# A change to a kernel

A Trainium2 kernel in raw Bass for eight cores. Each change is traced through the code before it is run; then its result is given, and at the end why.

## The inputs

From the reference program:

~~~python
kernel_name = 'mk_conv_preact_d1_conv_nchw192_9b1ea6'
_drawn_inputs = setup_inputs
def setup_inputs(seed: int = 0):
    np.random.seed(seed)
    _w = jnp.asarray
    def _rec_inputs():
        import jax
        import jax.numpy as jnp
        _gk = jax.random.key(seed)
        x = -0.0002221 + 1 * jax.random.normal(jax.random.fold_in(_gk, 1), (2, 192, 256, 256), jnp.float32)
        return x
    x = _rec_inputs()
    def _L0_conv_setup():
        import jax, jax.numpy as jnp
        import numpy as np
        DIM = 192
        HEADS = 8
        EPS = 1e-12
        def _l2norm(t):
            n = jnp.sqrt(jnp.sum(t * t, axis=-1, keepdims=True))
            return t / jnp.maximum(n, EPS)
        key = jax.random.key(seed)
        k1, k2, k3, k4 = jax.random.split(key, 4)
        b, c, h, w = (2, DIM, 256, 256)
        x = jax.random.normal(k1, (b, c, h, w), dtype=jnp.float32)
        qkv_w = jax.random.normal(k2, (3 * c, c), dtype=jnp.float32) * (1.0 / np.sqrt(c))
        dw_w = jax.random.normal(k3, (3 * c, 1, 3, 3), dtype=jnp.float32) * (1.0 / 3.0)
        proj_w = jax.random.normal(k4, (c, c), dtype=jnp.float32) * (1.0 / np.sqrt(c))
        temperature = jnp.ones((HEADS, 1, 1), dtype=jnp.float32)
        return {'x': x, 'qkv_w': qkv_w, 'dw_w': dw_w, 'proj_w': proj_w, 'temperature': temperature}
    _L0_conv_all = _L0_conv_setup()
    _L0_conv_in = {k: v for k, v in _L0_conv_all.items() if k in ('qkv_w', 'dw_w', 'proj_w', 'temperature', )}
    del _L0_conv_all
    return {
        "x": x,
        "L0_conv_qkv_w": _L0_conv_in["qkv_w"],
        "L0_conv_dw_w": _L0_conv_in["dw_w"],
        "L0_conv_proj_w": _L0_conv_in["proj_w"],
        "L0_conv_temperature": _L0_conv_in["temperature"],
    }
def setup_inputs(seed=0):
    import zlib
    import numpy as np
    out = dict(_drawn_inputs(seed))
    spreads = {'L0_conv_temperature': (1.0, 0.2)}
    factors = {}
    for name, (base, spread) in spreads.items():
        noise = np.random.default_rng([zlib.crc32(name.encode()), seed]).standard_normal(out[name].shape)
        drawn = base * np.exp(spread * noise) if base else spread * noise
        out[name] = jnp.asarray(drawn.astype(out[name].dtype))
    for name, factor in factors.items():
        out[name] = (out[name] * factor).astype(out[name].dtype)
    return out
~~~

## The kernel

This version passes the check below. Parts that the changes do not touch are left out, as marked.

~~~python
from contextlib import ExitStack
import numpy as np
from concourse import mybir
ALU = mybir.AluOpType
ACT = mybir.ActivationFunctionType
F32 = mybir.dt.float32
AX_X = mybir.AxisListType.X
CORES = 8
P = 128
BATCH, C, H, W = 2, 192, 256, 256
HEADS, HC = 8, 24
CHUNKS = 8
ROWS1 = H // CHUNKS
ROW_GROUPS, CHUNK_GROUPS = 2, 2
ROWS2 = ROWS1 // ROW_GROUPS
OWN = CHUNKS // CHUNK_GROUPS
REST = C - P
SETS1, SETS2 = ROWS1 + 2, ROWS2 + 2
# ... lines 19 to 22 left out
EXTRA = GROUP - HC
OUT_COLS = W + W // 2
LATE_HEADS = [6, 7, 4, 5]
HALF_HEADS = {"rest": [6, 7, 6, 7], "extra": [4, 5, 4, 5]}
GROUPS = 32
GN_EPS, NORM_EPS = 1e-5, 1e-12
BN = 512
GN_ROWS = 16
GN_CHUNK = GN_ROWS * W
# ... lines 32 to 37 stand in the diff
DMA = 16
TAPS = [(dy, dx) for dy in range(3) for dx in range(3)]
LAST = len(TAPS) - 1
CHUNK_HALVES, ROW_PAIRS = "own chunks, others", "even rows, odd rows"
TILES = {"k0": (8, C, None), "q0": (4, 0, None), "k_rest": (4, C + P, CHUNK_HALVES), "q_rest": (4, P, ROW_PAIRS),
         "v0": (8, 2 * C, None), "v_rest": (4, 2 * C + P, CHUNK_HALVES)}
NAMES = list(TILES)
SLOTS = {name: n for name, (n, _, _) in TILES.items()}
STAGE1, STAGE2 = NAMES[:4], NAMES[4:]
FIRST_SLOT = {name: sum(SLOTS[m] for m in NAMES[:i]) for i, name in enumerate(NAMES)}
ALL_SLOTS = sum(SLOTS.values())
QK_SLOTS = sum(SLOTS[m] for m in STAGE1)
USED_BY = {"k0": "v0", "q0": "v_rest"}
# ... lines 51 to 58 stand in the diff
    return tap_count(m, ROWS2 - 1, k) + half * (len(TAPS) - products(m, ROWS2 - 1))
def made(m, r, n):
    return sum(products(m, i) for i in range(r)) + n + 1
def added(m, r, n):
    return sum(products(m, i) - 1 for i in range(r) if products(m, i)) + n
U_RING = {"k0": 4, "q0": 4, "k_rest": 4, "q_rest": 2}
def u_schedule():
    def fills(g):
        tiles = STAGE2 if g >= SETS1 else ["q_rest"] + DVE_TILES if g % 2 else DVE_TILES
# ... lines 68 to 79 stand in the diff
    for r in range(ROWS1 + 1):
        if r:
            order += [(m, r - 1, j) for m in DVE_TILES for j in range(SLOTS[m] // 2)]
            if r % 2:
                order += [("row_pair", r - 1, 1)] + [("q_rest", r - 1, j) for j in range(2)]
        if r < ROWS1:
            if r % 2 == 0:
                order += [("row_pair", r, 0)]
            if r == 2:
                order += [("bias", 0, 0)]
    return order
def late_schedule():
    order = [("attn", 0, j) for j in range(4)]
# ... lines 93 to 98 stand in the diff
def attended_in(r):
    if r < 2:
        return []
    return [r - 2] if r < CAUGHT_UP else [r - 2, r - 1] if r == CAUGHT_UP else [r - 1]
def parted(r, fills):
    return [fills] if r == 2 else [fills[n:n + 2] for n in range(0, len(fills), 2)]
def conv_preact_core(nc, x_img, x_k, x_v, x_own, w_qkv_t, taps_in, proj_in, temperature, ident_in, group_avg_in, group_sel_in,
                     edge_mask_in, out):
# ... lines 107 to 112 stand in the diff
        return u_index[g, tile, SLOTS[tile] // 2 - 1] + 1
    def set_count(g):
        return max(n for f, n in u_index.items() if f[0] == g or f[:2] == (g + 1, "q_rest")) + 1
    def first_set(tile):
# ... lines 117 to 119 left out
    with ExitStack() as ctx:
        nc.disable_value_cache = True
        ctx.enter_context(nc.allow_non_contiguous_dma("norms of a few KB are permuted"))
        def sb(name, shape, dt=F32):
            return ctx.enter_context(nc.sbuf_tensor(name, shape, dt))
        def sem(name):
            return ctx.enter_context(nc.semaphore(name))
# ... lines 127 to 131 left out
        gn = sb("gn", [P, 16])
# ... lines 133 to 144 left out
        conv_mem = sb("conv_mem", [P, 36, W])
        group_avg = conv_mem[:, 34, 0:P]
# ... lines 147 to 152 left out
        product_mem = sb("product_mem", [P, 16, W])
# ... lines 154 to 159 left out
        conv = {"k0": two(0, 8) + [result_slots[:, 0:8]], "q0": two(16, 4) + [result_slots[:, 8:12]],
                "k_rest": two(24, 4) + [logits_mem[:, 0:4 * W].rearrange("p (s w) -> p s w", w=W)],
                "q_rest": [conv_mem[:, 32:36]] * 3,
                "v0": two(0, 8) + [conv_mem[:, 24:32], qk_mem[:, 2 * HEADS * W:].rearrange("p (s w) -> p s w", s=8)],
# ... lines 164 to 169 stand in the diff
            return conv[m][(r - 1) % 4] if r else conv[RING_OF[m]][(ROWS1 + r) % 3]
        k_t = qk_mem[:, 0:2 * C * CHUNKS].rearrange("p (x c s) -> p x c s", x=2, s=CHUNKS)
# ... lines 172 to 177 stand in the diff
        at_half = {"rest": at[:, CHUNKS:CHUNKS + OWN], "extra": at[:, CHUNKS + OWN:]}
        attended = [qk_mem[:, n * HEADS * W:(n + 1) * HEADS * W].rearrange("p (b w) -> p b w", b=4) for n in range(2)]
        proj = u_mem[:, u_start["k_rest"]:u_start["k_rest"] + HEADS * C].rearrange("p (h o) -> p h o", h=HEADS)
        v_extra = [u_mem[:, a:a + OWN * W].rearrange("p (s w) -> p s w", w=W)
                   for a in (u_start["k_rest"] + HEADS * C, u_start["k_rest"] + HEADS * C + OWN * W)]
        psum = ctx.enter_context(nc.psum_tensor("psum", [P, 8, BANK], F32))
        def small_bank(f):
            return psum[:, 2 + small_index[f] % 2, :]
        def late_bank(f):
            if f[:2] == ("projected", LAST_ROW) and f[2] >= 2:
                return psum[:, f[2] - 2, :]
            return psum[:, 2 + late_index[f] % LATE_BANKS, :]
# ... lines 190 to 196 stand in the diff
        product_made = {m: sem(f"product_made_{m}") for m in PRODUCTS}
        product_added = {m: sem(f"product_added_{m}") for m in PRODUCTS}
        taps_done = {m: sem(f"taps_done_{m}") for m in NAMES}
        small_ready, small_evac = sem("small_ready"), sem("small_evac")
        squared = sem("squared")
        scores_done = sem("scores_done")
        sums_ready, roots_ready, norms_ready, norm_step = sem("sums_ready"), sem("roots_ready"), sem("norms_ready"), sem("norm_step")
        norms_stored, scales_loaded = sem("norms_stored"), sem("scales_loaded")
        logits_ready, max_ready, exps_ready, soft_step, attn_ready = (sem("logits_ready"), sem("max_ready"), sem("exps_ready"),
                                                                     sem("soft_step"), sem("attn_ready"))
        proj_loaded, at_zeroed, attn_transposed = sem("proj_loaded"), sem("at_zeroed"), sem("attn_transposed")
        extra_copied, last_copied = [sem("extra_copied0"), sem("extra_copied1")], sem("last_copied")
        half_attended, attended_made, projected, late_evac = (sem("half_attended"), sem("attended_made"), sem("projected"),
                                                              sem("late_evac"))
        input_copied = sem("input_copied")
        out_stored = [sem("out_stored0"), sem("out_stored1")]
# ... lines 213 to 215 left out
        def used(engine, m, r):
            engine.wait_ge(small_ready, small_index[m, r, SLOTS[m] // 2 - 1 if m != "q_rest" else 1] + 1)
            engine.wait_ge(squared, squared_at[m, r, SLOTS[m] // 4 - 1])
        block = ctx.enter_context(nc.Block())
        @block.sync
        def _(sp):
            x_gn = x_img.rearrange("c h w -> (c h) w").rearrange("(p r) w -> p r w", p=P)
            def gn_load(k):
                r, n = GN_PARTS[k]
                sp.dma_start(gn_in[k % GN_RING][:, 0:n * W], x_gn[:, r:r + n, :]).then_inc(gn_loaded[k % GN_RING], DMA)
            def load_set(g):
                if g >= 2:
                    sp.wait_ge(u_ready, set_count(g - 2))
                source, t = (x_k, g) if g < SETS1 else (x_v, g - SETS1)
                sp.dma_start(x_ring[:, g % 2, :, :], source[:, t, :, :]).then_inc(x_loaded[g % 2], DMA)
            for k in range(GN_RING):
                gn_load(k)
            for k in range(GN_RING, len(GN_PARTS)):
                sp.wait_ge(gn_read, k - GN_RING + 1)
                gn_load(k)
            for tile, source in ((group_avg[:, :], group_avg_in), (group_sel[:, :, :], group_sel_in),
                                 (w_main[:, :], w_qkv_t[0:P, :]), (w_rest[0:REST, :], w_qkv_t[P:C, :]),
# ... lines 238 to 247 stand in the diff
                load_set(g)
                if g % 2 and 5 <= g < 5 + 2 * ROWS2:
                    copy_input((g - 5) // 2)
            def load_proj():
                sp.wait_ge(taps_done["k_rest"], tap_count("k_rest", ROWS1 - 1, LAST))
                sp.dma_start(proj, proj_in).then_inc(proj_loaded, DMA)
            v0_extra = [((GROUP * j + HC, OWN * half), REST * half + (EXTRA * j if j < 3 else GROUP)) for half in range(2) for j in range(4)]
            v_rest_extra = [((REST * half + GROUP * j + HC, 0), REST * half + GROUP + EXTRA * (j + 1)) for half in range(2) for j in range(2)]
            def copy_extra(r, tile, sources, copied, px=slice(0, W)):
                for rows, to in sources:
                    sp.dma_start(v_extra[r % 2][to:to + EXTRA, :, px],
                                 conv_of(tile, r)[rows[0]:rows[0] + EXTRA, rows[1]:rows[1] + OWN, px]).then_inc(copied, DMA)
            def gather_extra(r):
                if r >= 2:
                    sp.wait_ge(attended_made, 4 * (r - 1))
                sp.wait_ge(taps_done["v0"], tap_count("v0", r, LAST))
# ... lines 264 to 269 left out
                    sp.wait_ge(taps_done["v0"], half_taps("v0", e, LAST))
                    copy_extra(LAST_ROW, "v0", v0_extra, copied, slice(P * e, P * (e + 1)))
                    sp.wait_ge(taps_done["v_rest"], half_taps("v_rest", e, LAST))
                    copy_extra(LAST_ROW, "v_rest", v_rest_extra, copied, slice(P * e, P * (e + 1)))
            def store_norms():
                sp.wait_ge(norms_ready, 1)
                inv = nrm[:, 3]
                at = FIRST_SLOT
# ... lines 278 to 284 left out
                sp.dma_start(row_scale[:, :], q_norms.rearrange("(h c) s -> (c s) h", h=HEADS)).then_inc(scales_loaded, DMA)
                sp.wait_ge(small_ready, small_index["row_pair", ROWS1 - 2, 1] + 1)
                sp.dma_start(u_mem[0:LQ, u_start["q_rest"]:u_start["q_rest"] + HEADS * LK],
                             k_norms.rearrange("(o c) s -> o (c s)", o=1).partition_broadcast(LQ)).then_inc(scales_loaded, DMA)
# ... lines 289 to 298 left out
            for q in range(2):
                sp.wait_ge(out_stored[q], DMA * ROWS2 // 2)
        @block.gpsimd
# ... lines 302 to 308 stand in the diff
                        if n < PRODUCTS[m]:
                            add_product(m, r, n)
            def add_out(r):
                pool.wait_ge(late_evac, late_index["projected", r, 3] + (5 if r == LAST_ROW else 1))
                if r == 0:
                    pool.wait_ge(input_copied, DMA * ROWS2)
# ... lines 315 to 322 stand in the diff
                if r == 1:
                    pool.wait_ge(logits_ready, 1)
                    pool.memset(at, 0.0).then_inc(at_zeroed, 1)
# ... lines 326 to 329 left out
        def _(pe):
            pe.wait_ge(consts_loaded, CONSTS * DMA)
            pe.wait_ge(gn_dve, 1)
            pe.matmul(psum[:, 0, 0:2], group_avg[:, :], gn[:, 0:2], start=True, stop=True).then_inc(gn_pe, 1)
# ... lines 334 to 339 stand in the diff
                for i, m in enumerate(tiles, at):
                    n, col, halves = TILES[m]
                    rows, parts = (REST, 2) if halves else (P, 1)
                    for half in range(parts):
                        bias = bank[rows * half:rows * (half + 1), i:i + 1]
                        pe.matmul(bias, w_main[:, col:col + rows], gn_shift[:, 0:1], start=True, stop=False)
                        mm = pe.matmul(bias, w_rest[0:REST, col:col + rows], gn_shift[0:REST, 1:2], start=False, stop=True)
                return mm
            biases(STAGE1[:1], psum[:, 2, :]).then_inc(gn_pe, 1)
            seen = set()
            def first_conv(fills):
                for pair in (fills[n:n + 2] for n in range(0, len(fills), 2)):
                    last = []
                    for g, m, j in pair:
                        f = u_index[g, m, j]
# ... lines 355 to 364 stand in the diff
                            parts = [(bank[REST * half:REST * (half + 1)], REST, OWN * half + s, g) for half in range(2)]
                        elif halves == ROW_PAIRS:
                            parts = [(bank[REST * half:REST * (half + 1)], REST, s, g - 1 + half) for half in range(2)]
                        for to, width, s, x_set in parts:
                            pe.matmul(to, w_main[:, col:col + width], x_ring[:, x_set % 2, s:s + 3:2, :], start=True, stop=False)
                        last.append((parts, col))
                    for parts, col in last:
                        for to, width, s, x_set in parts:
                            rows, slot = slice(REST * (s % 2), REST * (s % 2 + 1)), CHUNKS + s // 2
                            mm = pe.matmul(to, w_rest[rows, col:col + width], x_ring[rows, x_set % 2, slot:slot + 2, :],
                                           start=False, stop=True)
                        mm.then_inc(u_ready, 1)
# ... lines 377 to 379 left out
            def convolve_row_pair(r, j):
# ... lines 381 to 385 left out
                for n in range(6):
                    ahead, dx = n // 3, n % 3
# ... lines 388 to 419 left out
            def by_pixels(r, fills):
# ... lines 421 to 429 left out
                first_conv(groups[4])
                if r % 2 == 0:
                    convolve_row_pair(r, 1)
                    to_pixels("q_rest", r, (0, 1))
# ... lines 434 to 442 stand in the diff
                    by_pixels(r - 1, step_fills1[r])
                else:
                    first_conv(step_fills1[0])
                if r == 0:
                    convolve_row_pair(r, 0)
                if r == 2:
                    free_small(("bias", 0, 0))
                    biases(STAGE2, small_bank(("bias", 0, 0))).then_inc(small_ready, 1)
# ... lines 451 to 453 left out
            def transpose_attn():
# ... lines 455 to 457 left out
                for j in range(4):
                    bank = late_bank(("attn", 0, j))
# ... lines 460 to 469 left out
            def attend_main(n):
                v0 = conv_of("v0", n)
# ... lines 472 to 480 left out
            def attend_half(n, phase):
# ... lines 482 to 487 left out
                for s in range(OWN):
                    for j in range(4):
                        part = "rest" if (j < 2) == (phase == 0) else "extra"
                        to = j if phase == 0 else (j + 2) % 4
# ... lines 492 to 496 left out
            def project(n):
                if n == 0:
                    pe.wait_ge(proj_loaded, DMA)
                order = [(h, j, half) for j in range(4) for half, h in enumerate((j, LATE_HEADS[j]))]
# ... lines 501 to 520 left out
            def attend_last(e):
                r, px, late = LAST_ROW, slice(P * e, P * (e + 1)), slice(W + P * e, W + P * (e + 1))
                v0, v_rest, extra = conv_of("v0", r), conv_of("v_rest", r), v_extra[r % 2]
                pe.wait_ge(taps_done["v0"], half_taps("v0", e, LAST))
# ... lines 525 to 530 left out
                pe.wait_ge(taps_done["v_rest"], half_taps("v_rest", e, LAST))
# ... lines 532 to 535 left out
                for phase in range(2):
                    if phase:
                        pe.wait_ge(half_attended, 4 * (r + 1 + e))
                    for s in range(OWN):
                        for j in range(4):
                            rest = (j < 2) == (phase == 0)
                            to = j if phase == 0 else (j + 2) % 4
# ... lines 543 to 547 left out
            def project_last(e):
                r = LAST_ROW
                order = [(h, j, half) for j in range(4) for half, h in enumerate((j, LATE_HEADS[j]))]
# ... lines 551 to 573 left out
            for r in range(1, ROWS2):
                parts = parted(r, step_fills2[r])
# ... lines 576 to 593 left out
        def _(act):
            def take_u(fills):
                for g, m, j in fills:
                    if g == SETS1 and j == 0:
                        act.wait_ge(bias_ready, 5)
                    if g == 0 and m == STAGE1[1] and j == 0:
                        act.wait_ge(bias_ready, 4)
                    f, t = u_index[g, m, j], g - first_set(m)
                    place = g % 4 if m != "q_rest" else g // 2 % 2
                    if j == 0 and g >= 4:
                        before = g - 4
                        if m == "q_rest":
                            act.wait_ge(small_ready, small_index["row_pair", before - 1, 1] + 1)
                        else:
                            tile, row, rows = (RING_OF[m], before, ROWS1) if before < SETS1 else (m, before - SETS1, ROWS2)
                            if row >= rows:
                                act.wait_ge(taps_done[tile], tap_count(tile, rows - 1, 5 if row == rows else LAST))
                            else:
                                if products(tile, row):
                                    act.wait_ge(product_made[tile], made(tile, row, products(tile, row) - 1))
                                row, k = (row - 1, 5) if products(tile, row) == 3 else (row, 2)
                                act.wait_ge(taps_done[tile], tap_count(tile, row, k))
# ... lines 616 to 622 stand in the diff
                        for s in range(2):
                            slot = FIRST_SLOT[m] + s0 + 2 * s
                            ins = act.activation(rows[:, s], bank[:, s], ACT.Identity, bias=edge_bias[:, edge, slot:slot + 1])
                    else:
                        i = NAMES.index(m)
                        ins = act.activation(rows, bank, ACT.Identity, bias=u_bias[:, i:i + 1])
                    ins.then_inc(u_evac, 1)
            def take_pixels(m, r, fills):
                for j in fills:
# ... lines 632 to 634 left out
                    if m == "k0":
                        to = k_t[:, j // 2, 0:P, 4 * (j % 2):4 * (j % 2 + 1)]
                    elif m == "k_rest":
                        to = k_t[:, j, P:C, :].rearrange("p c (e s) -> p c e s", e=2)
                    elif m == "q0":
                        to = q_t[:, r % 2, j, 0:P, :]
                    else:
                        to = q_t[:, :, j, P:C, :]
                    if m == "k_rest":
                        bank = small_bank(f).rearrange("p (s e c) -> p c e s", s=OWN, e=2)
                    elif m == "q_rest":
                        bank = small_bank(f).rearrange("p (s q c) -> p q c s", s=OWN, q=2)
                    else:
                        bank = small_bank(f).rearrange("p (s c) -> p c s", s=to.shape[2])
# ... lines 649 to 657 left out
            def square(m, r):
                if m in DVE_TILES:
                    act.wait_ge(taps_done[m], tap_count(m, r, LAST))
                if m == "q_rest":
                    act.wait_ge(small_evac, small_index["row_pair", r, 1] + 1)
                at = r // 2 if m == "q_rest" else r
                for s in range(SLOTS[m]):
                    n = squared_at[m, r, s // 4] - 1
                    if s % 4 == 0 and n:
                        act.wait_ge(squared, n)
                    slot = FIRST_SLOT[m] + s
                    ins = act.activation(junk[:, s % 4, :], conv_of(m, r)[:, s, :], ACT.Square, accum_out=sq_part[:, slot, at:at + 1])
                    if s % 4 == 3:
                        ins.then_inc(squared, 1)
# ... lines 672 to 683 left out
                    act.wait_ge(attended_made, 4 * (r - 3))
            def product(m, r, n):
                g, i = first_set(m) + r, NAMES.index(m)
                act.wait_ge(u_evac, u_count(g, m))
# ... lines 688 to 693 stand in the diff
                        act.wait_ge(product_added[tile], DMA * (added(tile, row, last) - 1))
                    to = product_of[m]
                act.activation(to, u[m][:, g % 4, :, n:n + W], ACT.Identity, scale=taps[:, i, n:n + 1]).then_inc(product_made[m], 1)
            def begin_products(tiles, r):
                for m in tiles:
                    product(m, r, 0)
                    product(m, r, 1)
            def end_products(tiles, r):
                for m in tiles:
                    for n in range(2, PRODUCTS[m]):
                        product(m, r, n)
            act.wait_ge(gn_dve, 3)
            act.activation(gn[:, 8:10], gn[:, 6:8], ACT.Sqrt).then_inc(gn_act, 1)
            act.wait_ge(bias_ready, 2)
            act.wait_ge(pads_zeroed, 1)
# ... lines 709 to 751 stand in the diff
                if r % 2 == 0:
                    take_row_pair(r, 1)
                    take_pixels("q_rest", r, (0, 1))
                    square("q_rest", r)
                elif r + 1 < ROWS1:
# ... lines 757 to 762 stand in the diff
                else:
                    take_u(step_fills1[0])
                    begin_products(DVE_TILES, r + 2)
                    take_row_pair(r, 0)
                if r == 2:
                    act.wait_ge(small_ready, small_index["bias", 0, 0] + 1)
                    act.activation(u_bias[:, len(STAGE1):], small_bank(("bias", 0, 0))[:, 0:len(STAGE2)], ACT.Identity).then_inc(small_evac, 1)
# ... lines 770 to 787 left out
            def take_out(n):
                if n >= 2:
                    act.wait_ge(out_stored[n % 2], DMA * (n // 2))
# ... lines 791 to 796 left out
                    ins = act.activation(logits[:, h, :], logits[:, h, :], ACT.Exp, bias=soft[:, 1, h:h + 1],
                                         accum_out=soft[:, 2, h:h + 1])
                ins.then_inc(exps_ready, 1)
# ... lines 800 to 807 stand in the diff
                if r == 2:
                    take_attn()
                for i, n in enumerate(attended_in(r)):
# ... lines 811 to 831 left out
            act.wait_ge(out_stored[r % 2], DMA * (r // 2))
            act.wait_ge(projected, 12 * r + 16)
            for s in range(2):
# ... lines 835 to 840 stand in the diff
                for j in range(n * W // BN):
# ... lines 842 to 849 stand in the diff
            dve.wait_ge(gn_pe, 1)
            dve.wait_ge(gn_dve, 1)
            dve.tensor_copy(gn[:, 4:5], psum[:, 0, 0:1]).then_inc(gn_step, 1)
            dve.tensor_tensor(gn[:, 2:3], gn[:, 0:1], psum[:, 0, 0:1], ALU.subtract).then_inc(gn_step, 1)
            dve.wait_ge(gn_step, 2)
            dve.scalar_tensor_tensor(gn[:, 5:6], gn[:, 2:3], gn[:, 2:3], gn[:, 1:2], ALU.mult, ALU.add).then_inc(gn_dve, 1)
            dve.wait_ge(gn_pe, 2)
            group = psum[:, 1, 0:4].rearrange("p (k v) -> p v k", v=2)
            dve.tensor_scalar(gn[:, 6:8], group[:, 1], GN_EPS, None, ALU.add).then_inc(gn_dve, 1)
            dve.tensor_scalar(gn_shift[:, :], group[:, 0], -1.0, None, ALU.mult)
            dve.wait_ge(gn_act, 1)
            dve.reciprocal(gn[:, 10:12], gn[:, 8:10]).then_inc(gn_step, 1)
            dve.wait_ge(gn_step, 3)
            dve.tensor_tensor(gn[:, 10:12], gn[:, 10:12], gn[:, 6:8], ALU.mult).then_inc(gn_step, 1)
            dve.wait_ge(gn_step, 4)
            dve.tensor_tensor(gn[:, 10:12], gn[:, 10:12], gn[:, 8:10], ALU.add).then_inc(gn_step, 1)
            dve.wait_ge(gn_step, 5)
            dve.tensor_scalar(gn[:, 12:14], gn[:, 10:12], 0.5, None, ALU.mult).then_inc(gn_step, 1)
            dve.wait_ge(gn_step, 6)
            dve.reciprocal(gn_scale[:, :], gn[:, 12:14]).then_inc(gn_dve, 1)
            dve.wait_ge(consts_loaded, CONSTS * DMA)
# ... lines 871 to 877 stand in the diff
                for i, m in list(enumerate(STAGE1))[part]:
# ... lines 879 to 884 stand in the diff
                for dx in range(3):
                    k = TAPS.index((2 * ahead, dx))
                    ins = dve.tensor_scalar(pair_diag[:, ahead, dx, :], ident[:, :], taps[:, i, k:k + 1], None, ALU.mult)
# ... lines 888 to 895 left out
            def half_tap(m, half, k):
                g, (dy, dx), first = SETS1 + LAST_ROW, TAPS[k], products(m, LAST_ROW)
                px = slice(P * half, P * (half + 1))
                acc = conv_of(m, LAST_ROW)[:, :, px]
                if k > first:
                    dve.wait_ge(taps_done[m], half_taps(m, half, k - 1))
                elif half == 0:
                    dve.wait_ge(product_added[m], DMA * added(m, LAST_ROW, k - 1))
                if dx == 0 and dy == 2:
                    dve.wait_ge(u_evac, u_count(g + dy, m))
                i = NAMES.index(m)
                dve.scalar_tensor_tensor(acc, u[m][:, (g + dy) % 4, :, dx + P * half:dx + P * (half + 1)], taps[:, i, k:k + 1], acc, ALU.mult,
                                         ALU.add).then_inc(taps_done[m], 1)
            def tap(m, r, k):
                g, (dy, dx) = first_set(m) + r, TAPS[k]
                acc = conv_of(m, r)
                if k == products(m, r):
                    if k:
                        dve.wait_ge(product_added[m], DMA * added(m, r, k - 1))
                else:
                    dve.wait_ge(taps_done[m], tap_count(m, r, k - 1))
                if dx == 0 and (dy == 2 or r == 0) or (k == products(m, r) and r == 0):
# ... lines 918 to 932 stand in the diff
                        if k >= products(m, r):
                            tap(m, r, k)
            def small(ins, semaphore, n):
                ins.then_inc(semaphore, 1)
                dve.wait_ge(semaphore, n)
            def sum_squares():
# ... lines 939 to 943 left out
                dve.tensor_tensor(sumsq[0:REST, a:], sumsq[0:REST, a:], odd_sumsq[:, :], ALU.add).then_inc(sums_ready, 1)
            def norms():
# ... lines 946 to 952 left out
            def make_logits():
                dve.wait_ge(scores_done, ROWS1)
                dve.wait_ge(scales_loaded, 2 * DMA)
# ... lines 956 to 961 left out
                dve.tensor_scalar(soft[:, 1], soft[:, 0], -1.0, None, ALU.mult).then_inc(max_ready, 1)
            def divide():
                dve.wait_ge(exps_ready, 1)
# ... lines 965 to 972 stand in the diff
                    if m == STAGE2[-1] and (r, k) in later:
                        later[r, k]()
            for half in range(2):
                for k in range(products("v0", LAST_ROW), len(TAPS)):
                    for m in STAGE2:
                        half_tap(m, half, k)
            dve.wait_ge(out_stored[LAST_ROW % 2], DMA * (LAST_ROW // 2))
            dve.wait_ge(projected, 12 * LAST_ROW + 16)
            for s in range(2, OWN):
                dve.tensor_copy(result[:, LAST_ROW % 2, s, :], late_bank(("projected", LAST_ROW, s))[:, 0:OUT_COLS]).then_inc(late_evac, 1)
def chunk_order(group):
    own = list(range(OWN * group, OWN * (group + 1)))
    return own + [s for s in range(CHUNKS) if s not in own]
def v_channels():
    main = [list(range(HC * h, HC * (h + 1))) for h in range(HEADS)]
    extra = main[4] + main[5]
    parts = [main[h] + extra[EXTRA * n:EXTRA * (n + 1)] for n, h in enumerate((0, 1, 2, 3, 6, 7))]
# ... lines 990 to 994 left out
        for half in range(2):
# ... lines 996 to 1004 left out
def kernel(x, L0_conv_qkv_w, L0_conv_dw_w, L0_conv_proj_w, L0_conv_temperature):
# ... lines 1006 to 1008 left out
    group_avg = np.where(p[:, None] // 4 == p[None, :] // 4, 0.25, 0.0).astype(np.float32)
# ... lines 1010 to 1016 left out
    for m in NAMES:
        _, col, halves = TILES[m]
# ... lines 1019 to 1036 left out
    for b in range(BATCH):
        for chunk_group in range(CHUNK_GROUPS):
            order = chunk_order(chunk_group)
# ... lines 1040 to 1063 left out
~~~

## The check

Each version is built for the chip and then run in the instruction-level simulator with its race detector on. The run must end, and the outputs must be finite and agree with the reference within bounds. A version can fail by a data race, a semaphore race, a deadlock, NaN or inf, wrong values, a read of memory that it has not written, or a refusal by the build. The simulator fills memory that was never written with NaN and refuses most reads of bytes that still belong to an earlier tile.

## Change 1, to the kernel above

~~~diff
--- before.py
+++ after.py
@@ -32,6 +32,8 @@
 GN_PER_PARTITION = C * H // P
 GN_PARTS = [(r, GN_ROWS) for r in range(0, GN_PER_PARTITION, GN_ROWS)][:-1] + [
     (GN_PER_PARTITION - 16, 8), (GN_PER_PARTITION - 8, 4), (GN_PER_PARTITION - 4, 4)]
+FOLD_AFTER = 17
+FOLDED = 6 * sum(n for _, n in GN_PARTS[:FOLD_AFTER]) * W // BN - 3
 X_SLOTS = CHUNKS + CHUNKS // 2
 GN_RING = 4
 BANK = 512
@@ -51,8 +53,9 @@
 RING_OF = {v: k for k, v in USED_BY.items()} | {m: m for m in STAGE1}
 DVE_TILES = ["k0", "q0", "k_rest"]
 PRODUCTS = {m: 2 for m in DVE_TILES + STAGE2}
+PRODUCTS["v_rest"] = 3
 def products(m, r):
-    return 0 if m in DVE_TILES and r == 0 else PRODUCTS[m]
+    return 0 if m != "q_rest" and r == 0 else PRODUCTS[m]
 def tap_count(m, r, k):
     return sum(len(TAPS) - products(m, n) for n in range(r)) + k - products(m, r) + 1
 def half_taps(m, half, k):
@@ -68,12 +71,11 @@
         return [(g, m, j) for m in tiles for j in range(SLOTS[m] // 2)]
     first1 = fills(0) + fills(1) + fills(2)
     steps1 = [fills(r + 3) for r in range(ROWS1)]
-    steps1[-1] += fills(SETS1 + 1) + fills(SETS1 + 2)
+    steps1[-1] += fills(SETS1 + 1)
     steps2 = [fills(SETS1 + r + 3) if r + 3 < SETS2 else [] for r in range(ROWS2 + 1)]
+    steps2[0] = fills(SETS1 + 2) + steps2[0]
     return first1, steps1, steps2
 def fill_groups(r, fills):
-    if r + 1 == ROWS1:
-        return [[], [], [], fills[:2], fills[2:]]
     return [fills[2 * n:2 * n + 2] for n in range(4)] + [fills[8:]]
 def small_fill_schedule():
     order = []
@@ -93,6 +95,8 @@
     for n in range(ROWS2):
         order += [(what, n, j) for what in ("attended", "projected") for j in range(4)]
     return order
+FIRST_BANKS = [0, 1, 6, 7]
+WARM_UP = 7
 CAUGHT_UP = ROWS2 - 1
 LAST_ROW = ROWS2 - 1
 LATE_BANKS = 6
@@ -107,6 +111,7 @@
     first_fills1, step_fills1, step_fills2 = u_schedule()
     u_order = first_fills1 + sum(step_fills1, []) + sum(step_fills2, [])
     u_index = {f: n for n, f in enumerate(u_order)}
+    u_banks = [FIRST_BANKS[n % len(FIRST_BANKS)] if n < len(first_fills1) else n % 2 for n in range(len(u_order))]
     small_index = {f: n for n, f in enumerate(small_fill_schedule())}
     late_index = {f: n for n, f in enumerate(late_schedule())}
     def u_count(g, tile):
@@ -164,6 +169,7 @@
                 "v_rest": two(16, 4) + [conv_mem[:, 32:36], junk[:, :, :]]}
         product_of = {"k0": product_mem[:, 0:8], "q0": product_mem[:, 8:12], "k_rest": product_mem[:, 12:16],
                       "v0": product_mem[:, 0:8], "v_rest": product_mem[:, 8:12]}
+        v_rest_products = [product_mem[:, 8:12], product_mem[:, 12:16]]
         def conv_of(m, r):
             if m in STAGE1:
                 return conv[m][r % 3]
@@ -172,6 +178,7 @@
         q_t = qk_mem[:, 2 * C * CHUNKS:].rearrange("p (q x c s) -> p q x c s", q=2, x=2, s=OWN)
         gn_in = [u_mem[:, GN_CHUNK * q:GN_CHUNK * (q + 1)] for q in range(GN_RING)]
         bn = qk_mem[:, 0:GN_PER_PARTITION * W // BN * 6].rearrange("p (k s) -> p k s", s=6)
+        bn_stats = bn.rearrange("p k s -> p (k s)")
         k_scale = u_mem[0:LQ, u_start["q_rest"]:u_start["q_rest"] + HEADS * LK].rearrange("p (h n) -> p h n", h=HEADS)
         at = u_mem[:, u_start["q_rest"]:u_start["q_rest"] + 2 * CHUNKS * P].rearrange("p (s n) -> p s n", n=P)
         at_main = at[:, 0:CHUNKS]
@@ -190,7 +197,7 @@
         consts_loaded, late_consts_loaded = sem("consts_loaded"), sem("late_consts_loaded")
         gn_loaded = [sem(f"gn_loaded{q}") for q in range(GN_RING)]
         gn_read, gn_step, gn_dve = sem("gn_read"), sem("gn_step"), sem("gn_dve")
-        gn_pe, gn_act = sem("gn_pe"), sem("gn_act")
+        gn_pe, gn_act, bn_folded = sem("gn_pe"), sem("gn_act"), sem("bn_folded")
         weights_scaled, bias_ready, pads_zeroed, diag_made = sem("weights_scaled"), sem("bias_ready"), sem("pads_zeroed"), sem("diag_made")
         x_loaded = [sem("x_loaded0"), sem("x_loaded1")]
         u_ready, u_evac = sem("u_ready"), sem("u_evac")
@@ -238,10 +245,10 @@
                                  (w_rest[REST:P, :], w_qkv_t[P:C, :]), (edge_mask[:, :, :], edge_mask_in)):
                 sp.dma_start(tile, source).then_inc(consts_loaded, DMA)
             load_set(0)
-            load_set(1)
             for tile, source in ((taps[:, :, :], taps_in), (ident[:, :], ident_in),
                                  (temp[:, :], temperature.partition_broadcast(LQ))):
                 sp.dma_start(tile, source).then_inc(late_consts_loaded, DMA)
+            load_set(1)
             def copy_input(r):
                 sp.dma_start(out[:, r], x_own[:, r]).then_inc(input_copied, DMA)
             for g in range(2, SETS1 + 4):
@@ -302,7 +309,8 @@
         def _(pool):
             def add_product(m, r, n):
                 pool.wait_ge(product_made[m], made(m, r, n))
-                pool.dma_start(conv_of(m, r), product_of[m], accum_op=ALU.add).then_inc(product_added[m], DMA)
+                source = v_rest_products[n - 1] if m == "v_rest" else product_of[m]
+                pool.dma_start(conv_of(m, r), source, accum_op=ALU.add).then_inc(product_added[m], DMA)
             def add_products(tiles, r):
                 for n in range(1, max(PRODUCTS[m] for m in tiles)):
                     for m in tiles:
@@ -315,8 +323,7 @@
                 pool.dma_start(out[:, r], result[:, r % 2], accum_op=ALU.add).then_inc(out_stored[r % 2], DMA)
             for r in range(1, ROWS1):
                 add_products(DVE_TILES, r)
-            for r in range(2):
-                add_products(STAGE2, r)
+            add_products(STAGE2, 1)
             for r in range(ROWS2 + 1):
                 if r + 2 < ROWS2:
                     add_products(STAGE2, r + 2)
@@ -334,6 +341,8 @@
             pe.wait_ge(gn_dve, 2)
             pe.matmul(psum[:, 1, 0:2], group_sel[:, 0, :], gn[:, 4:6], start=True, stop=True)
             pe.matmul(psum[:, 1, 2:4], group_sel[:, 1, :], gn[:, 4:6], start=True, stop=True).then_inc(gn_pe, 1)
+            for n in range(WARM_UP):
+                pe.matmul(psum[:, 7, 0:W], group_avg[:, :], conv_mem[:, 35, :], start=n == 0, stop=n + 1 == WARM_UP)
             pe.wait_ge(gn_dve, 4)
             pe.wait_ge(weights_scaled, 2)
             def biases(tiles, bank, at=0):
@@ -355,10 +364,11 @@
                         if g not in seen:
                             seen.add(g)
                             pe.wait_ge(x_loaded[g % 2], DMA * (g // 2 + 1))
-                        if f >= 2:
-                            pe.wait_ge(u_evac, f - 1)
+                        before = [n for n in range(f) if u_banks[n] == u_banks[f]]
+                        if before:
+                            pe.wait_ge(u_evac, before[-1] + 1)
                         n, col, halves = TILES[m]
-                        bank = psum[:, f % 2, :]
+                        bank = psum[:, u_banks[f], :]
                         s = 4 * (j // 2) + j % 2
                         parts = [(bank, P, s, g)]
                         if halves == CHUNK_HALVES:
@@ -434,9 +444,9 @@
                 elif r + 1 < ROWS1:
                     convolve_row_pair(r + 1, 0)
                 make_scores(r)
-            first_conv(first_fills1[:2])
+            first_conv(first_fills1[:4])
             biases(STAGE1[1:], psum[:, 3, :], 1).then_inc(gn_pe, 1)
-            first_conv(first_fills1[2:])
+            first_conv(first_fills1[4:])
             pe.wait_ge(bias_ready, 4)
             for r in range(ROWS1):
                 if r:
@@ -616,7 +626,7 @@
                     act.wait_ge(u_ready, f + 1)
                     s0 = 4 * (j // 2) + j % 2
                     rows = u[m][:, place, s0:s0 + 3:2, 1:W + 1]
-                    bank = psum[:, f % 2, :].rearrange("p (s w) -> p s w", s=2)
+                    bank = psum[:, u_banks[f], :].rearrange("p (s w) -> p s w", s=2)
                     first = 1 if m == "q_rest" else 0
                     if t in (first, (SETS1 if m in STAGE1 else SETS2) - 1):
                         edge = 0 if t == first else 1
@@ -688,6 +698,14 @@
                 if n == 0:
                     free_conv(m, r)
                     to = conv_of(m, r)
+                elif m == "v_rest":
+                    if added(m, r, 0):
+                        act.wait_ge(product_added[m], DMA * added(m, r, 0))
+                    else:
+                        act.wait_ge(product_added["q0"], DMA * added("q0", ROWS1 - 1, PRODUCTS["q0"] - 1))
+                    if n == 2 and r == 2:
+                        act.wait_ge(product_added["k_rest"], DMA * added("k_rest", ROWS1 - 1, PRODUCTS["k_rest"] - 1))
+                    to = v_rest_products[n - 1]
                 else:
                     tile, row, last = (m, r, n) if m in STAGE1 or added(m, r, n) > 1 else (RING_OF[m], ROWS1 - 1, PRODUCTS[RING_OF[m]])
                     if added(tile, row, last) > 1:
@@ -709,43 +727,29 @@
             act.wait_ge(late_consts_loaded, LATE_CONSTS * DMA)
             n = u_count(1, DVE_TILES[-1])
             take_u(first_fills1[:n])
-            begin_products(DVE_TILES, 1)
-            taken, n = n, u_count(2, DVE_TILES[0])
-            take_u(first_fills1[taken:n])
-            end_products(DVE_TILES, 1)
-            take_u(first_fills1[n:])
+            product("k0", 1, 0)
+            take_u(first_fills1[n:n + 2])
+            product("k0", 1, 1)
+            take_u(first_fills1[n + 2:n + 4])
+            product("q0", 1, 0)
+            product("q0", 1, 1)
+            take_u(first_fills1[n + 4:n + 6])
+            product("k_rest", 1, 0)
+            product("k_rest", 1, 1)
+            take_u(first_fills1[n + 6:])
             def take_step(r, fills):
                 groups = fill_groups(r, fills)
-                if r + 1 == ROWS1:
-                    square("k0", r)
-                    square("q0", r)
                 take_u(groups[0])
                 take_pixels("k0", r, (0, 1))
-                if r + 2 < ROWS1:
-                    end_products(DVE_TILES[:1], r + 2)
                 take_u(groups[1])
                 take_pixels("k0", r, (2, 3))
-                if r + 2 == ROWS1:
-                    product("v0", 0, 0)
-                elif r + 2 < ROWS1:
-                    end_products(DVE_TILES[1:], r + 2)
                 take_u(groups[2])
-                if r + 2 == ROWS1:
-                    product("v0", 0, 1)
                 take_pixels("q0", r, (0, 1))
-                if r + 1 < ROWS1:
-                    square("k0", r)
-                if r + 2 == ROWS1:
-                    product("v_rest", 0, 0)
+                square("k0", r)
                 take_u(groups[3])
                 take_pixels("k_rest", r, (0, 1))
-                if r + 1 < ROWS1:
-                    square("q0", r)
-                if r + 2 == ROWS1:
-                    product("v_rest", 0, 1)
+                square("q0", r)
                 take_u(groups[4])
-                if r + 2 == ROWS1:
-                    begin_products(STAGE2, 1)
                 square("k_rest", r)
                 if r + 3 < ROWS1:
                     begin_products(DVE_TILES[:1], r + 3)
@@ -757,6 +761,9 @@
                     take_row_pair(r + 1, 0)
                 if r + 3 < ROWS1:
                     begin_products(DVE_TILES[1:], r + 3)
+                elif r + 2 >= ROWS1:
+                    begin_products(STAGE2, r + 3 - ROWS1)
+                    end_products(STAGE2, r + 3 - ROWS1)
             for r in range(ROWS1):
                 if r:
                     take_step(r - 1, step_fills1[r])
@@ -800,8 +807,6 @@
             take_step(ROWS1 - 1, step_fills2[0])
             act.wait_ge(sums_ready, 1)
             act.activation(nrm[:, 0], sumsq[:, :], ACT.Sqrt).then_inc(roots_ready, 1)
-            begin_products(STAGE2, 2)
-            end_products(STAGE2, 2)
             for r in range(1, ROWS2):
                 parts = parted(r, step_fills2[r])
                 take_u(sum(parts[0:1], []))
@@ -835,6 +840,13 @@
                 act.activation(result[:, r % 2, s, :], late_bank(("projected", r, s))[:, 0:OUT_COLS], ACT.Identity).then_inc(late_evac, 1)
         @block.vector
         def _(dve):
+            def fold(parts, chunks):
+                dve.wait_ge(gn_read, parts)
+                dve.bn_aggr(gn[:, 0:2], bn_stats[:, 0:6 * chunks]).then_inc(bn_folded, 1)
+                dve.wait_ge(bn_folded, 1)
+                dve.memset(bn_stats[:, FOLDED:FOLDED + 1], float(BN * chunks)).then_inc(bn_folded, 1)
+                dve.tensor_copy(bn_stats[:, FOLDED + 1:FOLDED + 2], gn[:, 0:1]).then_inc(bn_folded, 1)
+                dve.tensor_scalar(bn_stats[:, FOLDED + 2:FOLDED + 3], gn[:, 1:2], float(BN * chunks), None, ALU.mult).then_inc(bn_folded, 1)
             at = 0
             for k, (_, n) in enumerate(GN_PARTS):
                 dve.wait_ge(gn_loaded[k % GN_RING], DMA * (k // GN_RING + 1))
@@ -842,8 +854,11 @@
                     ins = dve.bn_stats(bn[:, at, :], gn_in[k % GN_RING][:, BN * j:BN * (j + 1)])
                     at += 1
                 ins.then_inc(gn_read, 1)
+                if k + 1 == FOLD_AFTER:
+                    fold(k + 1, at)
             dve.wait_ge(gn_read, len(GN_PARTS))
-            dve.bn_aggr(gn[:, 0:2], bn.rearrange("p k s -> p (k s)")).then_inc(gn_dve, 1)
+            dve.wait_ge(bn_folded, 4)
+            dve.bn_aggr(gn[:, 0:2], bn_stats[:, FOLDED:]).then_inc(gn_dve, 1)
             rows = u_mem[:, :].rearrange("p (r w) -> p r w", w=PAD)
             dve.memset(rows[:, :, 0:1], 0.0)
             dve.memset(rows[:, :, PAD - 1:PAD], 0.0).then_inc(pads_zeroed, 1)
@@ -871,7 +886,7 @@
             dve.wait_ge(gn_dve, 4)
             dve.tensor_scalar(w_main[:, :], w_main[:, :], gn_scale[:, 0:1], None, ALU.mult).then_inc(weights_scaled, 1)
             dve.tensor_scalar(w_rest[:, :], w_rest[:, :], gn_scale[:, 1:2], None, ALU.mult).then_inc(weights_scaled, 1)
-            for part, bank in ((slice(0, 1), 2), (slice(1, len(STAGE1)), 3)):
+            def biases(part, bank):
                 dve.wait_ge(gn_pe, 3 + part.start)
                 dve.tensor_copy(u_bias[:, part], psum[:, bank, part]).then_inc(bias_ready, 1)
                 dve.wait_ge(bias_ready, 1 + 2 * part.start)
@@ -879,6 +894,7 @@
                     slots = slice(FIRST_SLOT[m], FIRST_SLOT[m] + SLOTS[m])
                     ins = dve.tensor_scalar(edge_bias[:, :, slots], edge_mask[:, :, slots], u_bias[:, i:i + 1], None, ALU.mult)
                 ins.then_inc(bias_ready, 1)
+            biases(slice(0, 1), 2)
             dve.wait_ge(late_consts_loaded, LATE_CONSTS * DMA)
             i = NAMES.index("q_rest")
             for ahead in range(2):
@@ -918,15 +934,20 @@
                     dve.wait_ge(u_evac, u_count(g + dy, m))
                 i = NAMES.index(m)
                 if k == 0:
+                    if m in STAGE2:
+                        used(dve, RING_OF[m], ROWS1 - 3)
                     dve.tensor_scalar(acc, u[m][:, (g + dy) % 4, :, dx:dx + W], taps[:, i, k:k + 1], None, ALU.mult).then_inc(
                         taps_done[m], 1)
                     return
                 dve.scalar_tensor_tensor(acc, u[m][:, (g + dy) % 4, :, dx:dx + W], taps[:, i, k:k + 1], acc, ALU.mult,
                                          ALU.add).then_inc(taps_done[m], 1)
-            for dy in range(3):
-                for m in DVE_TILES:
-                    for dx in range(3):
-                        tap(m, 0, 3 * dy + dx)
+            def first_row(tiles, done=0):
+                order = [(m, 3 * dy + dx) for dy in range(3) for m in tiles for dx in range(3)]
+                for m, k in order[done:]:
+                    tap(m, 0, k)
+            tap("k0", 0, 0)
+            biases(slice(1, len(STAGE1)), 3)
+            first_row(DVE_TILES, 1)
             for r in range(1, ROWS1):
                 for k in range(len(TAPS)):
                     for m in DVE_TILES:
@@ -965,8 +986,9 @@
                 small(dve.reciprocal(soft[:, 3], soft[:, 2]), soft_step, 3)
                 dve.tensor_tensor(logits[:, :, :], logits[:, :, :],
                                   soft[:, 3].rearrange("p (h o) -> p h o", o=1).to_broadcast([LQ, HEADS, LK]), ALU.mult).then_inc(attn_ready, 1)
-            later = {(1, 2): sum_squares, (1, 3): norms, (1, LAST): make_logits, (2, 4): divide}
-            for r in range(LAST_ROW):
+            later = {(1, 3): sum_squares, (1, 4): norms, (2, 2): make_logits, (2, 6): divide}
+            first_row(STAGE2)
+            for r in range(1, LAST_ROW):
                 order = [(m, k) for k in range(len(TAPS)) for m in STAGE2 if k >= products(m, r)]
                 for m, k in order:
                     tap(m, r, k)
~~~

### Trace

1. The diff, hunk by hunk.
 - `FOLD_AFTER`, `FOLDED`: a number of parts, and a column index into the bn statistics in `qk_mem`.
 - `PRODUCTS["v_rest"] = 3`; `products` is 0 in row 0 for all these tiles.
 - `u_schedule`: set SETS1+2 moves to `steps2[0]`; `fill_groups` loses its last-row case.
 - `FIRST_BANKS`, `u_banks`: the first fills use PSUM banks 0, 1, 6, 7.
 - `v_rest_products`: `product_mem[:, 8:12]` and `[:, 12:16]`.
 - `bn_stats`, `bn_folded`, `fold`: earlier partial aggregation.
 - SP: `load_set(1)` moves behind the late constants.
 - Pool: adds read `v_rest_products[n - 1]`; the row 0 adds for stage 2 go.
 - PE: seven warm-up matmuls into bank 7; waits by `u_banks`; four fills precede the second biases.
 - ACT: `product` has a v_rest branch; the order of products changes.
 - DVE: `biases` becomes a function, `first_row` is added, `later` has new keys.

2. Fold. GN_PER_PARTITION is 192·256/128 = 384 rows, so 192 chunks of 512. Seventeen parts of 16 rows are 136 chunks, and FOLDED = 816 − 3 = 813. The final read has 1152 − 813 = 339 numbers, which is 113 triples. `dve.wait_ge(gn_read, parts)` orders the statistics, and `bn_folded` 1 orders the read of `gn` and the overwrite of the last triple. `dve.wait_ge(bn_folded, 4)` orders the second aggregation. Count 69632 and M2 as variance times count fit the triple form. Nothing is found.

3. First fills and banks. There are 8 + 10 + 8 = 26 fills. Fill 4 takes bank 0 and waits for `u_evac` 1; fill 26 takes bank 0 after fill 24 and waits for 25; fill 27 takes bank 1 after fill 25 and waits for 26. Could a later user of banks 6 and 7 meet an unread fill? Fills 22 and 23 are covered by the wait for 26, which comes before any scores. The warm-up writes bank 7 from the same engine; the Trainium skill says that PSUM writes of matmuls land in issue order. Its operand `conv_mem[:, 35, :]` is likely `group_sel`, but that line is left out.

4. Start-up cycle? PE needs `u_evac` 1 for fill 4. ACT evacuates the four k0 fills on `bias_ready` 2. DVE's `tap("k0", 0, 0)` waits for `u_count(0, "k0")` = 4, then `biases(slice(1, 4), 3)` waits for `gn_pe` 4, which PE raises after four fills that need no evacuation. ACT's q0 fill waits for `bias_ready` 4. No cycle closes. Where `edge_mask` lies is left out.

5. Products of stage 1. Row 1 is made among the first fills, row 2 at r = 0, and rows 3 to 31 in `take_step(0..28)`. With two products each, the removed `end_products` loops were empty. `take_step(30)` makes stage 2 row 1, and `take_step(31)` row 2. Rows 3 and later stand in lines left out.

6. v_rest buffers. `end_products(STAGE2, 1)` calls `product("v_rest", 1, 2)`, which writes `v_rest_products[1]`, that is `product_mem[:, 12:16]`. These bytes are `product_of["k_rest"]`, the source of Pool's accumulate DMA for k_rest row 31. Does anything make ACT wait for that DMA? `added("v_rest", 1, 0)` is 0, so the else branch waits for `product_added["q0"]` at DMA·31. The k_rest wait is under `if n == 2 and r == 2`, so row 1, the first user, skips it. v0's product waits for k0 only.

7. Could another wait in ACT imply it? Pool issues k0, q0, k_rest in that order, on separate semaphores, and the Trainium skill says that DMAs are not ordered by queue; the q0 completion comes from the earlier one anyway. Fill (35, v_rest) waits through `RING_OF` for q0 row 31 tap 2; fill (35, v0) for k0 tap 2. DVE's order at k = 2 is k0, q0, k_rest, so the wait for `product_added["k_rest"]` comes after the q0 tap that ACT observed. `square("k_rest", 30)` reaches only row 30. `take_row_pair(30, 1)` and `take_pixels` reach no k_rest row past 30. `free_conv` has left-out lines, but its conv target is the q0 buffer, with no visible tie to k_rest row 31. No printed edge orders the DMA's read of 12:16 before ACT's write. Row 2's wait comes one row too late.

8. Stage 2 row 0 on DVE. `conv_of(m, 0)` is the buffer of index 32 % 3 = 2, last held by row 29, and `used(dve, RING_OF[m], ROWS1 - 3)` waits for row 29's transposes and squares. Pool no longer adds row 0, and `made` and `added` count it as 0. This closes.

9. `later`. The keys are (1, 3), (1, 4), (2, 2), (2, 6), and the call needs `m == STAGE2[-1]`, which is v_rest. The order keeps only `k >= products(m, r)`, so v_rest in row 2 visits k = 3 to 8. Is (2, 2) reached? It is not: `make_logits` is never called. `max_ready` is incremented only there, and Pool's `pool.wait_ge(logits_ready, 1)` and `divide`'s `exps_ready` then have no visible way to be met. The run would stall in stage 2, at about row 2.

10. Weighing. Two faults remain. The missing call to `make_logits` is certain, and it would hang the run in stage 2. The unordered write to `product_mem[:, 12:16]` comes earlier, at the end of `take_step(30)`, and lacks an ordering edge on every schedule, although the DMA has probably ended by then in time. A detector that goes by ordering reports it before the stall is reached. The forecast is a data race between ACT's third v_rest product of row 1 and the k_rest row 31 accumulate DMA; the stall is the runner-up.

Verdict before the run: it fails with a data race (chance of passing: 3 in 100).

### Result

The version failed with a data race.

~~~text
RaceCondition: Single-core race (core 0)
WRITE(product_mem) without proper synchronization with prior op READ(product_mem) that updates product_added_k_rest to 496, but this WRITE only waited on product_added_k_rest >= 480. The prior op is SDMA packets on SWDGE queue 0 (qPoolDynamic) engines 0,1,2,3,4,5,6,7,8,9,10,11,12,13,14,15 (#92 on engine 0).
Prior Instruction I-680 :  PL DMACopy wait:S[product_made_k_rest]>=62 out=[dt.float32@conv_mem_set+7168:[[9216, 128], [1, 1024]]] in=[dt.float32@product_mem_set+3072:[[4096, 128], [1, 1024]]] queue=qPoolDynamic mode=Copy oob_is_err=True cce_op=AluOpType.add single_packet=False ant_dge_precooked=False  update:S[product_added_k_rest]+=16
Current Instruction I-10768 : ACT Activation wait:S[product_added_q0]>=496 out=[dt.float32@product_mem_set+3072:[[4096, 128], [1, 1024]]] in=[dt.float32@u_mem_set+11354:[[18576, 128], [258, 4], [1, 256]], 0, dt.float32@taps_set+47:[[54, 128], [1, 1]], 0] func=ActivationFunctionType.Identity  update:S[product_made_v_rest]++1
~~~

## Trying a fix

Step 6 found it: `WRITE(product_mem)` is row 1's third v_rest product, I-10768, waiting only for `product_added_q0` 496; I-680 is k_rest row 31's add, needing 31·16 = 496. `r == 2` must be `r == 1`. Three further slips of the change are mended too.

~~~diff
--- before.py
+++ after.py
@@ -310,4 +310,6 @@
             def add_product(m, r, n):
                 pool.wait_ge(product_made[m], made(m, r, n))
+                if n > 1:
+                    pool.wait_ge(product_added[m], DMA * added(m, r, n - 1))
                 source = v_rest_products[n - 1] if m == "v_rest" else product_of[m]
                 pool.dma_start(conv_of(m, r), source, accum_op=ALU.add).then_inc(product_added[m], DMA)
@@ -704,5 +706,5 @@
                     else:
                         act.wait_ge(product_added["q0"], DMA * added("q0", ROWS1 - 1, PRODUCTS["q0"] - 1))
-                    if n == 2 and r == 2:
+                    if n == 2 and r == 1:
                         act.wait_ge(product_added["k_rest"], DMA * added("k_rest", ROWS1 - 1, PRODUCTS["k_rest"] - 1))
                     to = v_rest_products[n - 1]
@@ -987,5 +989,5 @@
                 dve.tensor_tensor(logits[:, :, :], logits[:, :, :],
                                   soft[:, 3].rearrange("p (h o) -> p h o", o=1).to_broadcast([LQ, HEADS, LK]), ALU.mult).then_inc(attn_ready, 1)
-            later = {(1, 3): sum_squares, (1, 4): norms, (2, 2): make_logits, (2, 6): divide}
+            later = {(1, 3): sum_squares, (1, 4): norms, (2, 3): make_logits, (2, 6): divide}
             first_row(STAGE2)
             for r in range(1, LAST_ROW):
@@ -998,5 +1000,6 @@
                 for k in range(products("v0", LAST_ROW), len(TAPS)):
                     for m in STAGE2:
-                        half_tap(m, half, k)
+                        if k >= products(m, LAST_ROW):
+                            half_tap(m, half, k)
             dve.wait_ge(out_stored[LAST_ROW % 2], DMA * (LAST_ROW // 2))
             dve.wait_ge(projected, 12 * LAST_ROW + 16)
~~~

ACT now waits for k_rest's 496 before its first write there; Pool issues that add without needing ACT's later work. Pool orders v_rest's second accumulate behind its first. `make_logits` runs at (2, 3), v_rest's first visited tap. The guard stops the last row from adding v_rest's tap 2 twice and miscounting `taps_done`. The left-out rows 3 to 15 on ACT, and the users of `product_mem` there, are the remaining risk; passing is likelier than not. Chance of passing: 77 in 100.

The patched version passed the check.

The pass confirms that the patches hold together; it was not run on a chip. No run tested one hunk alone, so the three further slips rest on the code. The try's "`r == 2` must be `r == 1`" is too strict: dropping only the `r` test would also put the wait before the first write. The patch cures the race. It gives up the overlap of v_rest's two accumulates within a row, which had no order between them.

## Why change 1 failed

The rule: a compute engine's write to bytes that a DMA reads must come after that read; the DMA's full completion count shows it, through the engine's own wait or through something it waited for that itself came after that count. It comes from the message and from the Trainium skill's page on DMA. Before the change v_rest had no third product, so k_rest's source bytes were not shared. A chip could be harmed too: if the DMA is still reading, k_rest's sum takes v_rest's product.

The trace in hindsight. The forecast was right. Step 6 decided it. Step 7's doubt about left-out `free_conv` lines is settled by the message: what ACT had observed of k_rest ended one row short.

Step 10 is false in "Two faults remain": by the code there are four. Pool's n = 1 and n = 2 accumulates into one `conv_of("v_rest", r)` have no wait between them. The last loop also calls `half_tap` for v_rest at k = 2, which ACT's third product already covers.

Step 9's missed `make_logits` is real by the code, though no run reached it. The patched version mends all four.

Steps 3 and 4 noted left-out lines for `group_sel` and `edge_mask`.

To carry over. When a tile gains one more product in a buffer taken over from another tile, find the first row that writes that buffer and check that the write is ordered after the old reader's last full completion count, for instance by a wait on its own semaphore or by a chain of waits that contains one. The count of a DMA issued earlier is no substitute. Then check every loop and callback key that assumed the old product count, and that accumulates into the same bytes still wait for each other.
